# A change to a kernel

A Trainium2 kernel in raw Bass. Each change is traced through the code before it is run; then its result is given, and at the end why.

## The inputs

The reference program's inputs, by name, type and shape:

~~~text
x: float32 [8, 112, 256]
ctx_1024: float32 [8, 375, 256]
mask_Bx1xS2_ik0: int32 [8, 1, 375]
L0_attn_in_proj_w: float32 [1024, 256]
L0_attn_conv_w: float32 [512, 1, 4]
L0_attn_conv_b: float32 [512]
L0_attn_x_proj_w: float32 [96, 512]
L0_attn_dt_head_w: float32 [512, 64]
L0_attn_dt_head_b: float32 [512]
L0_attn_out_proj_w: float32 [256, 512]
L0_attn_D: float32 [512]
L0_xattn_Wq: float32 [256, 256]
L0_xattn_bq: float32 [256]
L0_xattn_Wk: float32 [256, 256]
L0_xattn_bk: float32 [256]
L0_xattn_Wv: float32 [256, 256]
L0_xattn_bv: float32 [256]
L0_xattn_Wo: float32 [256, 256]
L0_xattn_bo: float32 [256]
L0_ffn_gate_w: float32 [8, 256]
L0_ffn_shared_gate: float32 [512, 256]
L0_ffn_shared_up: float32 [512, 256]
L0_ffn_shared_down: float32 [256, 512]
L0_ffn_r_gate: float32 [8, 512, 256]
L0_ffn_r_up: float32 [8, 512, 256]
L0_ffn_r_down: float32 [8, 256, 512]
~~~

## The kernel

This version passes the check below. Parts that the changes do not touch are left out, as marked.

~~~python
import numpy as np
import concourse.bass as bass
from concourse import mybir
from contextlib import ExitStack
B, L, DM = 8, 112, 256
DI, N, R, W = 512, 16, 64, 4
S2 = 375
H, DK = 16, 16
F, E = 512, 8
P = 128
C = DI // P
MC = DM // P
T = B * L
HT = T // 2
HL = L // 2
# ... lines 16 to 21 stand in the diff
ARENA = 21500
TURN = 8
LEAD = 2
# ... lines 25 to 28 left out
I32 = mybir.dt.int32
ALU = mybir.AluOpType
ACT = mybir.ActivationFunctionType
AX = mybir.AxisListType
def spread(ap, axis, n):
    a = ap.unsqueeze(axis)
    shape = list(a.shape)
    shape[axis] = n
    return a.broadcast_to(shape)
def decoder_kernel(nc, io, out):
    with ExitStack() as ctx:
        def sb(name, shape, dt=F32):
            return ctx.enter_context(nc.sbuf_tensor(name, shape, dt))
        def sem(name):
            return ctx.enter_context(nc.semaphore(name))
        bank = [ctx.enter_context(nc.psum_tensor(f"bank{i}", [P, 512], F32)) for i in range(8)]
        ident = sb("ident", [P, P])
        neg_ident = sb("neg_ident", [P, P])
        ones = sb("ones", [P, P])
# ... lines 48 to 58 left out
        step_gain = sb("step_gain", [P, L])
        conv_w = sb("conv_w", [P, C, W])
        vecs = sb("vecs", [P, 3, C])
# ... lines 62 to 72 stand in the diff
        def field(n):
            at_rec[0] += n
            return slice(at_rec[0] - n, at_rec[0])
        MASKS = N
# ... lines 77 to 83 stand in the diff
        ks_all = arena[:, 0:L * BN].rearrange("p (t n) -> p t n", t=L)
        m_g = sb("m_g", [P, C, N + 1, B])
        m_b = sb("m_b", [P, C, P])
        s_b = sb("s_b", [P, C, P])
        outer = sb("outer", [P, C, BN])
# ... lines 89 to 109 left out
        at = [0]
        def take(n):
            at[0] += n
            assert at[0] <= ARENA, at[0]
            return arena[:, at[0] - n:at[0]]
# ... lines 115 to 123 left out
        k_sq = take(L * B).rearrange("p (t b) -> p t b", b=B)
        ks_t = take(P)[0:L, :]
        kd_row = y_a[:, 0:LP].rearrange("p t c b -> p (t c b)")[:, 0:L * N].rearrange("p (t n) -> p t n", n=N)
        sp_a = x_in.rearrange("p c t b -> p (c t b)")[:, 0:HL * C * B]
        sp_e = x_in.rearrange("p c t b -> p (c t b)")[:, HL * C * B:2 * HL * C * B]
# ... lines 129 to 140 stand in the diff
        at[0] = 0
        y_g = take(C * T).rearrange("p (c b t) -> p c b t", c=C, b=B)
        prob_t = [y_g.rearrange("p c b t -> p (c b t)")[:, i * KC * 4 * L:(i + 1) * KC * 4 * L]
# ... lines 144 to 151 stand in the diff
        row_max = [take(P) for _ in range(2)]
        o_raw = take(4 * L).rearrange("p (g q) -> p g q", g=4)
        assert at[0] <= L * BN
        rec_flat = rec[:, :, :].rearrange("p t f -> p (t f)")
        k_t = [rec_flat[:, i * 4 * S2:(i + 1) * 4 * S2].rearrange("p (g s) -> p g s", g=4) for i in range(2)]
        v_at, v_n = 2 * 4 * S2, KC * H * 32
        v_t = [rec_flat[:, v_at + i * v_n:v_at + (i + 1) * v_n].rearrange("p (k h e) -> p k h e", k=KC, h=H) for i in range(2)]
        mask_f = rec_flat[:, v_at + 2 * v_n:v_at + 2 * v_n + S2]
        q_s = eps_a[:, :, :, :].rearrange("p t c b -> p (t c b)").rearrange("p (g t) -> p g t", g=4)
        mask_i = [sb(f"mask_i{i}", [P, S2], I32) for i in range(2)]
# ... lines 162 to 185 stand in the diff
        conv_ready, conv_step, x_ready = sem("conv_ready"), sem("conv_step"), sem("x_ready")
        lo_ready, lo_moved = sem("lo_ready"), sem("lo_moved")
        kq_ready, kq_moved = sem("kq_ready"), sem("kq_moved")
        dt_ready, sp_act, sp_dve = sem("dt_ready"), sem("sp_act"), sem("sp_dve")
        tab, row_done, row_moved = sem("tab"), sem("row_done"), sem("row_moved")
        kt_ready, kt_moved, sq_ready, sq_moved = sem("kt_ready"), sem("kt_moved"), sem("sq_ready"), sem("sq_moved")
        base_ready, err_ready, g_ready, y_saved = sem("base_ready"), sem("err_ready"), sem("g_ready"), sem("y_saved")
        e_copied, a_ready, mgm_ready = sem("e_copied"), sem("a_ready"), sem("mgm_ready")
        mg_ready, ur_ready, v_ready = sem("mg_ready"), sem("ur_ready"), sem("v_ready")
        trace1_ready, gram1_ready, spread_ready = sem("trace1_ready"), sem("gram1_ready"), sem("spread_ready")
        trace_ready, gram_ready, bd_ready = sem("trace_ready"), sem("gram_ready"), sem("bd_ready")
# ... lines 197 to 202 left out
        now_ready, ma0_ready = sem("now_ready"), sem("ma0_ready")
        att_in, ctx_in = sem("att_in"), [sem("ctx_in0"), sem("ctx_in1")]
        y_step, yb_half, yb_ready, proj_ready, qb_ready = sem("y_step"), sem("yb_half"), sem("yb_ready"), sem("proj_ready"), sem("qb_ready")
        h1_ready, h2_ready, ln, std_ready, x1_ready = sem("h1_ready"), sem("h2_ready"), sem("ln"), sem("std_ready"), sem("x1_ready")
        x1b_ready, x1t_ready, x1t_moved, x1t_copied = sem("x1b_ready"), sem("x1t_ready"), sem("x1t_moved"), sem("x1t_copied")
        kp_ready, kp_moved, vp_ready, vp_moved = sem("kp_ready"), sem("kp_moved"), sem("vp_ready"), sem("vp_moved")
        qp_ready, q_moved, q_copied, msk = sem("qp_ready"), sem("q_moved"), sem("q_copied"), sem("msk")
        qbd_ready, sc_ready, max_ready, mxt_ready = sem("qbd_ready"), sem("sc_ready"), sem("max_ready"), sem("mxt_ready")
        qa_ready, qmx_ready, st_ready, exp_ready = sem("qa_ready"), sem("qmx_ready"), sem("st_ready"), sem("exp_ready")
        pv_ready, o_copied, ot_ready, inv_ready, att_ready = sem("pv_ready"), sem("o_copied"), sem("ot_ready"), sem("inv_ready"), sem("att_ready")
        cleared = sem("cleared")
# ... lines 214 to 231 stand in the diff
                sp.dma_start(dst[:, :], io[name]).then_inc(const_in, 16)
            sp.dma_start(block_mask[:, :, :], io["c_bmask"]).then_inc(const_in, 16)
            sp.dma_start(pick[:, :], io["c_pick"]).then_inc(const_in, 16)
            sp.dma_start(spread_u[:, :], io["c_spread"]).then_inc(const_in, 16)
            sp.dma_start(tile_mask[:, :], io["c_tile"]).then_inc(const_in, 16)
            sp.dma_start(xt, io["xt"]).then_inc(pre_in, 16)
            sp.dma_start(w_in, io["w_in"]).then_inc(pre_in, 16)
            sp.dma_start(conv_w[:, :, :], io["conv_w"]).then_inc(const_in, 16)
            sp.dma_start(vecs[:, :, :], io["vecs"]).then_inc(const_in, 16)
            sp.dma_start(w_dt_lo, io["w_lo"]).then_inc(const_in, 16)
            sp.dma_start(w_k, io["w_k"]).then_inc(const_in, 16)
            sp.dma_start(w_q, io["w_q"]).then_inc(const_in, 16)
            sp.dma_start(w_dt, io["w_dt"]).then_inc(const_in, 16)
            sp.dma_start(w_out[:, :, :], io["w_out"]).then_inc(const_in, 16)
            sp.dma_start(bias_qk[:, :, :], io["bias_qk"]).then_inc(const_in, 16)
            sp.dma_start(bias_rows[:, :, :], io["bias_rows"]).then_inc(const_in, 16)
            sp.wait_ge(kt_moved, 1)
            sp.dma_start(ks_dram, ks_t).then_inc(k_out, 16)
            sp.wait_ge(k_out, 16)
            sp.wait_ge(sp_dve, 2 * 6)
            sp.wait_ge(row_moved, 4)
            sp.wait_ge(sq_moved, 2)
            for q in range(4):
# ... lines 255 to 272 stand in the diff
            sp.wait_ge(y_out, 16 * B)
        @block.tensor
        def _(pe):
            mm = nc.tensor.matmul
# ... lines 277 to 353 left out
            zeros = m_b[:, :, :].rearrange("p c n -> p (c n)")
# ... lines 355 to 451 left out
            def batch(b, par, loads, first=False, last=False):
                nxt = b + 1
                for g in range(4):
# ... lines 455 to 475 left out
                    if last:
                        pe.wait_ge(qa_ready, LEAD + b * 4 + (g + 1))
                    else:
                        pe.wait_ge(kp_moved, LEAD + nxt * 4 + (g + 1))
                    if g < 3:
                        turn_max(b, g + 1)
# ... lines 482 to 488 stand in the diff
            for k in range(KC):
                v_project(0, 0, k, bank[1 + k])
            pe.wait_ge(yb_ready, 1)
            pe.wait_ge(yb_half, 2)
# ... lines 493 to 499 left out
            def turn_rows(src, ready, done, first_bank):
                for b in range(B):
                    if ready is not None:
                        pe.wait_ge(ready, b + 1)
                    for m in range(MC):
                        last = nc.tensor.transpose(bank[first_bank + 2 * m + b // 4][:, (b % 4) * L:(b % 4 + 1) * L],
                                                   src[0:L, b, m * P:(m + 1) * P], ident[0:L, 0:L])
                    last.then_inc(done, 1)
# ... lines 508 to 537 left out
            turn_rows(x2, x2_ready, x2t_ready, 0)
            pe.wait_ge(x2t_moved, 2)
            pe.wait_ge(x2t_copied, 2)
            for b in range(B):
                for m in range(MC):
# ... lines 543 to 584 stand in the diff
            dve.wait_ge(const_in, 16 * 19)
            v.memset(x_in[:, :, 0:W - 1, :], 0.0).then_inc(zeroed, 1)
            v.memset(x_a[:, L:LP], 0.0).then_inc(zeroed, 1)
            v.memset(kq[:, L:LP, 0:B], 0.0).then_inc(zeroed, 1)
            v.memset(kq[:, 0:2, B:2 * B], 0.0).then_inc(zeroed, 1)
            v.memset(rec[:, L - 1, F_NEXT.start:F_TINY.start], 0.0).then_inc(zeroed, 1)
            v.memset(m_g[:, :, :, :], 0.0).then_inc(zeroed, 1)
            v.memset(m_b[:, :, :], 0.0).then_inc(zeroed, 1)
            v.memset(s_b[:, :, :], 0.0).then_inc(zeroed, 1)
# ... lines 594 to 600 left out
            for c in range(C):
# ... lines 602 to 610 left out
                for w in range(W):
                    win = x_in[:, c, w:w + L, :].rearrange("p t b -> p (t b)")
                    if w == 0:
                        ins = v.tensor_scalar(acc_c, win, conv_w[:, c, 0:1], None, ALU.mult)
                    else:
                        dve.wait_ge(conv_step, c * W + w)
                        ins = v.scalar_tensor_tensor(acc_c, win, conv_w[:, c, w:w + 1], acc_c, ALU.mult, ALU.add)
# ... lines 618 to 754 left out
            def layer_norm(src, src_ready, rows_per, dst, n, done):
                for b in range(B):
                    dve.wait_ge(src_ready, b // rows_per + 1)
                    v.bn_stats(stat[0:L, 6 * b:6 * b + 6], src[0:L, b, :]).then_inc(ln, 1)
                for b in range(B):
                    dve.wait_ge(ln, n * 17 + b + 1)
                    v.bn_aggr(mean_var[:, b, :], stat[0:L, 6 * b:6 * b + 6]).then_inc(ln, 1)
                dve.wait_ge(std_ready, n + 1)
                v.reciprocal(stat[0:L, 160:168], stat[0:L, 64:72]).then_inc(ln, 1)
                dve.wait_ge(ln, n * 17 + 17)
                for b in range(B):
                    v.tensor_scalar(dst[0:L, b, :], src[0:L, b, :], mean_var[:, b, 0:1], stat[0:L, 160 + b:161 + b],
                                    ALU.subtract, ALU.mult).then_inc(done, 1)
# ... lines 768 to 825 left out
            for c in range(C):
                v.scalar_tensor_tensor(y_g[:, c], x_a[:, 0:L, c, :].rearrange("p t b -> p b t"), vecs[:, 2, c:c + 1],
                                       y_a[:, 2:LP, c, :].rearrange("p t b -> p b t"), ALU.mult, ALU.add).then_inc(y_step, 1)
            dve.wait_ge(y_step, C)
            for c in range(2, C):
                ins = v.tensor_tensor(y_g[:, c], y_g[:, c], z_a[:, :, c, :].rearrange("p t b -> p b t"), ALU.mult)
            ins.then_inc(yb_ready, 1)
            v.tensor_scalar(q_bias, bias_qk[:, 0, :], DK ** -0.5, None, ALU.mult).then_inc(qb_ready, 1)
            dve.wait_ge(cleared, 4)
            prepare_mask(0, 0, 1)
            for g in range(4):
# ... lines 837 to 843 stand in the diff
                                xb[0:L, 2 * j:2 * j + 2, :], ALU.add).then_inc(h1_ready, 1)
            layer_norm(h1, h1_ready, 2, x1, 0, x1_ready)
            for hf in range(2):
                dve.wait_ge(x1t_ready, 4 * hf + 4)
                v.tensor_copy(x1t[:, 1, hf * HT:(hf + 1) * HT], bank[6 + hf][:, 0:HT]).then_inc(x1t_moved, 1)
            dve.wait_ge(qb_ready, 1)
            for hf in range(2):
                for g in range(2, 4):
                    dve.wait_ge(qp_ready, 4 * hf + g + 1)
                    v.tensor_scalar(q_s[:, g, hf * HT:(hf + 1) * HT], bank[4 * hf + g][:, 0:HT], DK ** -0.5,
                                    q_bias[:, g:g + 1], ALU.mult, ALU.add).then_inc(q_moved, 1)
# ... lines 855 to 864 left out
            def move_turned(dst, ready, moved):
                for hf in range(2):
                    dve.wait_ge(ready, 4 * hf + 4)
                    v.tensor_copy(dst[:, 1, hf * HT:(hf + 1) * HT], bank[2 + hf][:, 0:HT]).then_inc(moved, 1)
# ... lines 869 to 878 left out
            v.tensor_reduce(top_logit[0:L, :], logits, AX.X, ALU.max).then_inc(top, 1)
            dve.wait_ge(top, 1)
            v.tensor_tensor(lg[0:L], logits, spread(top_logit[0:L, :], 2, E), ALU.is_equal).then_inc(top, 1)
            dve.wait_ge(top, 2)
            v.tensor_tensor(lg[0:L], lg[0:L], spread(tie_rank[0:L, :], 1, B), ALU.mult).then_inc(top, 1)
            dve.wait_ge(top, 3)
# ... lines 885 to 918 stand in the diff
            act.wait_ge(const_in, 16 * 19)
            for c in range(C):
                act.wait_ge(conv_step, (c + 1) * W)
                a(x_a[:, 0:L, c, :], conv[:, c % 2, :].rearrange("p (t b) -> p t b", b=B), ACT.Silu,
                  bias=vecs[:, 0, c:c + 1]).then_inc(x_ready, 1)
            for n in range(2 * C):
                c, hf = n // 2, n % 2
                act.wait_ge(xz_ready, 2 * C + n + 1)
                a(z_a[:, hf * HL:(hf + 1) * HL, c, :], bank[n % 4][:, 0:HT].rearrange("p (t b) -> p t b", b=B),
                  ACT.Silu).then_inc(z_done, 1)
# ... lines 929 to 962 left out
            def move_turned(dst, ready, moved, first_bank):
                for hf in range(2):
                    act.wait_ge(ready, 4 * hf + 4)
                    nc.scalar.copy(dst[:, 0, hf * HT:(hf + 1) * HT], bank[first_bank + hf][:, 0:HT]).then_inc(moved, 1)
# ... lines 967 to 982 left out
            for hf in range(2):
                for g in range(2):
                    act.wait_ge(qp_ready, 4 * hf + g + 1)
                    a(q_s[:, g, hf * HT:(hf + 1) * HT], bank[4 * hf + g][:, 0:HT], ACT.Identity,
                      bias=q_bias[:, g:g + 1], scale=DK ** -0.5).then_inc(q_copied, 1)
            batch(0, first=True)
            with act.Fori(1, B) as b:
                batch(b)
            copy_values(B - 1)
            move_turned(at_t, att_t_ready, att_copied, 0)
            deviation(1)
# ... lines 994 to 1008 stand in the diff
            pool.wait_ge(zeroed, 12)
            pool.wait_ge(ks_in, 64)
            pool.wait_ge(row_moved, 4)
            pool.wait_ge(tab, 8)
            with pool.Fori(0, L // 2) as i:
                for par in range(2):
# ... lines 1015 to 1017 left out
                    nc.gpsimd.tensor_copy(now[par][:, 0:REC], rec[:, bass.ds(t, 1), :].rearrange("p o f -> p (o f)")).then_inc(now_ready, 1)
# ... lines 1019 to 1027 left out
                    nc.gpsimd.tensor_tensor(flat_m, flat_m, outer[:, 1:C, :], ALU.add).then_inc(ma_ready, 1)
# ... lines 1029 to 1031 left out
                nc.gpsimd.memset(v_t[par][:, :, :, DK:], 1.0).then_inc(cleared, 1)
                nc.gpsimd.memset(row_max[par], 0.0).then_inc(cleared, 1)
            for c in range(2):
# ... lines 1035 to 1045 stand in the diff
                nc.gpsimd.tensor_tensor(q_bd[g % 2], spread(q_s[:, g, bass.ds(b * L, L)], 1, 4),
                                        spread(head_rows, 2, L), ALU.mult).then_inc(qbd_ready, 1)
            def q_max_blocks(b, g, fresh=False):
                pool.wait_ge(qa_ready, LEAD + b * 4 + (g + 1))
                if not fresh:
                    pool.wait_ge(st_ready, LEAD + b * 4 * KC + KC * (g - 1))
# ... lines 1052 to 1068 left out
            nc.gpsimd.tensor_tensor(xb[0:L], x1[0:L], spread(bias_rows[0:L, 1, :], 1, B), ALU.add).then_inc(x1b_ready, 1)
            q_max_blocks(0, 0, fresh=True)
            batch(0, first=True)
# ... lines 1072 to 1088 stand in the diff
    small = np.zeros((P, 64), f)
    small[:, 0:8] = (p[:, None] % B == np.arange(B))
    small[:, 8:12] = (p[:, None] // 32 == np.arange(4))
    small[:, 16:32] = (p[:, None] // B == np.arange(N))
    small[:, 32:48] = NS_A * small[:, 16:32]
    mask_row, max_row = p % 32 == DK, p % 32 == DK + 1
    small[:, 48] = np.where(mask_row, NEG, np.where(max_row, 0.0, 1.0))
# ... lines 1096 to 1101 stand in the diff
    row_of = 32 * (np.arange(C * B) // B) + np.arange(C * B) % B
    pick = np.concatenate([p[:, None] == row_of, p[:, None] == row_of + B], 1).astype(f)
    return {
        "c_ident": np.eye(P, dtype=f), "c_neg": -np.eye(P, dtype=f), "c_ones": np.ones((P, P), f),
# ... lines 1106 to 1111 stand in the diff
    return w.reshape(-1, n, w.shape[-1]).transpose(1, 0, 2)
def _pad_heads(w):
# ... lines 1114 to 1119 stand in the diff
    i = {k.replace("L0_", ""): np.asarray(a) for k, a in inputs.items()}
    x = i["x"]
    xp = i["attn_x_proj_w"]
    bq, bk = _pad_heads(i["xattn_bq"]), _pad_heads(i["xattn_bk"])
    bq.reshape(H, 32)[:, DK] = DK ** 0.5
    bk.reshape(H, 32)[:, DK] = 1.0
    bk.reshape(H, 32)[:, DK + 1] = 1.0
    arrays = {
# ... lines 1128 to 1139 left out
        "wq": _chunks(_pad_heads(i["xattn_Wq"]).T),
        "wk": _chunks(_pad_heads(i["xattn_Wk"]).T),
        "wv": _chunks(i["xattn_Wv"].T),
        "wo": _chunks(i["xattn_Wo"].T),
# ... lines 1144 to 1152 stand in the diff
    sent, io = {}, {}
    for name, a in arrays.items():
        a = np.ascontiguousarray(a)
        sent[f"in_{name}"] = a
        io[name] = nc.dram_tensor(f"in_{name}", a.shape, mybir.dt.from_np(a.dtype), kind="ExternalInput").ap()
# ... lines 1158 to 1161 left out
~~~

## The check

Each version is built for the chip and then run in the instruction-level simulator with its race detector on. The run must end, and the outputs must be finite and agree with the reference within bounds. A version can fail by a data race, a semaphore race, a deadlock, NaN or inf, wrong values, a read of memory that it has not written, or a refusal by the build. The simulator fills memory that was never written with NaN and refuses most reads of bytes that still belong to an earlier tile. The race detector takes semaphore waits and drains, with what follows from them, as order. Queue order serves between TensorE's matmuls and transposes, except in the row-tile case below; on another engine it does not order a compute instruction's write after an earlier compute instruction's read, whatever the distance. It also counts as data races, when nothing orders them, two engines on one PSUM bank and 32-partition quadrant, reads included; two matmuls from different row tiles of one tiling mode into one bank and quadrant; and two Pool instructions in which different Q7 cores both read or both write the same 16 partitions, the cores being counted from each operand's start partition. A wait on an engine's compute instruction covers its earlier compute instructions. Most reads of SBUF or PSUM bytes last written under another tensor's name are refused, padding included.

## Change 1, to the kernel above

~~~diff
--- before.py
+++ after.py
@@ -16,6 +16,8 @@
 BN = B * N
 KC = 3
 KW = S2 // KC
+NT = (T + E * (P - 1)) // P
+EW = MC * 2 * F + C * DM
 LP = L + 2
 BETA = 0.9
 NS_A, NS_B, NS_C = 3.4445, -4.775, 2.0315
@@ -62,11 +64,21 @@
         bias_qk = sb("bias_qk", [P, 2, 4])
         bias_rows = sb("bias_rows", [P, 2, DM])
         w_out = sb("w_out", [P, C, DM])
-        x_a = sb("x_a", [P, LP, C, B])
-        z_a = sb("z_a", [P, L, C, B])
-        eps_a = sb("eps_a", [P, L, C, B])
-        y_a = sb("y_a", [P, LP, C, B])
-        kq = sb("kq", [P, LP, 2 * B])
+        tables = sb("tables", [P, E * EW])
+        t_at = [0]
+        def table(t, *dims):
+            n = int(np.prod(dims))
+            t_at[0] += t * n
+            flat = tables[:, t_at[0] - t * n:t_at[0]]
+            if len(dims) == 2:
+                return flat.rearrange("p (t c b) -> p t c b", t=t, c=dims[0])
+            return flat.rearrange("p (t n) -> p t n", t=t)
+        y_a = table(LP, C, B)
+        x_a = table(LP, C, B)
+        z_a = table(L, C, B)
+        kq = table(LP, 2 * B)
+        assert t_at[0] >= E // 2 * EW
+        eps_a = table(L, C, B)
         k_col = sb("k_col", [P, L])
         ks_col = sb("ks_col", [P, L])
         at_rec = [0]
@@ -77,7 +89,8 @@
         F_COL, F_TRACE, F_ROW, F_NEXT = field(1), field(N + 1), field(N), field(N)
         F_AK, F_TINY, F_KQ = field(1), field(1), field(2 * B)
         REC = at_rec[0]
-        rec = sb("rec", [P, L, REC])
+        rec = table(L, REC)
+        assert t_at[0] <= E * EW
         now_all = [sb(f"now{i}", [P, MASKS + REC + 2 * B]) for i in range(2)]
         now = [x[:, MASKS:] for x in now_all]
         arena = sb("arena", [P, ARENA])
@@ -129,12 +142,13 @@
         sp_u = xt.rearrange("p m t -> p (m t)")[:, 0:HL * C * B]
         sp_l = w_in.rearrange("p m t -> p (m t)")[:, 0:HL * C * B]
         at[0] = L * BN
+        wo = take(MC * DM).rearrange("p (m e) -> p m e", m=MC)
+        w_gate = take(MC * E).rearrange("p (m e) -> p m e", m=MC)
+        xb = take(B * DM).rearrange("p (b d) -> p b d", b=B)
+        shared_at = at[0]
         wq = take(MC * 512).rearrange("p (m e) -> p m e", m=MC)
         wk = take(MC * 512).rearrange("p (m e) -> p m e", m=MC)
         wv = take(MC * DM).rearrange("p (m e) -> p m e", m=MC)
-        wo = take(MC * DM).rearrange("p (m e) -> p m e", m=MC)
-        w_gate = take(MC * E).rearrange("p (m e) -> p m e", m=MC)
-        xb = take(B * DM).rearrange("p (b d) -> p b d", b=B)
         ctx_t = [take(MC * S2).rearrange("p (m s) -> p m s", m=MC) for _ in range(2)]
         stat = take(168)
         row_inv = take(H)
@@ -144,8 +158,9 @@
                   .rearrange("p (k q) -> p k q", k=KC) for i in range(2)]
         x1t = take(MC * T).rearrange("p (m t) -> p m t", m=MC)
         x1 = take(B * DM).rearrange("p (b d) -> p b d", b=B)
+        att = take(B * DM).rearrange("p (b d) -> p b d", b=B)
         h1 = take(B * DM).rearrange("p (b d) -> p b d", b=B)
-        att = take(B * DM).rearrange("p (b d) -> p b d", b=B)
+        hid_at = at[0] - B * DM
         q_bd = [take(4 * L).rearrange("p (h q) -> p h q", h=4) for _ in range(2)]
         q_mx = [take(4 * L).rearrange("p (h q) -> p h q", h=4) for _ in range(2)]
         q_aug = [take(L) for _ in range(2)]
@@ -162,24 +177,40 @@
         q_bias = small[:, 60:64]
         x2 = xb
         at_t = x1t
-        x2t = q_s[:, 0:MC, :]
+        x2t = arena[:, 0:MC * T].rearrange("p (m t) -> p m t", m=MC)
         xs = att
         acc = x1
         lg, top_logit, top_rank = stat[:, 96:160].rearrange("p (b e) -> p b e", b=B), stat[:, 80:88], stat[:, 88:96]
         score = stat[:, 72:80]
         onehot = sb("onehot", [P, B, E])
-        xst = rec_flat[:, 0:MC * T].rearrange("p (m t) -> p m t", m=MC)
-        hid = rec_flat[:, MC * T:MC * T + C * T].rearrange("p (c t) -> p c t", c=C)
-        gate = arena[:, 0:2 * HT].rearrange("p (u t) -> p u t", u=2)
-        z_flat = z_a[:, :, :, :].rearrange("p t c b -> p (t c b)")
-        wg = z_flat[:, 0:MC * F].rearrange("p (m f) -> p m f", m=MC)
-        wu = z_flat[:, MC * F:2 * MC * F].rearrange("p (m f) -> p m f", m=MC)
-        wd = y_a[:, 0:2 * C * DM // (C * B)].rearrange("p t c b -> p (t c b)").rearrange("p (s c d) -> p s c d", s=2, c=C)
-        wg2 = x_a[:, 0:32].rearrange("p t c b -> p (t c b)").rearrange("p (m f) -> p m f", m=MC)
-        wu2 = x_a[:, 32:64].rearrange("p t c b -> p (t c b)").rearrange("p (m f) -> p m f", m=MC)
-        wg_s, wu_s = [wg, wg2], [wu, wu2]
-        fin = x_a[:, 64:72].rearrange("p t c b -> p (t c b)")
-        stat3 = x_a[:, 80:82].rearrange("p t c b -> p (t c b)")
+        shared = arena[:, shared_at:shared_at + EW]
+        wg = shared[:, 0:MC * F].rearrange("p (m f) -> p m f", m=MC)
+        wu = shared[:, MC * F:2 * MC * F].rearrange("p (m f) -> p m f", m=MC)
+        wd = shared[:, 2 * MC * F:EW].rearrange("p (c d) -> p c d", c=C)
+        hid = arena[:, hid_at:hid_at + C * T].rearrange("p (c t) -> p c t", c=C)
+        gate = arena[:, MC * T:MC * T + 2 * HT].rearrange("p (u t) -> p u t", u=2)
+        w_r = tables[:, :].rearrange("p (e w f) -> p e w f", e=E, f=F)
+        rows_in = [arena[:, MC * T + 2 * HT + i * DM:MC * T + 2 * HT + (i + 1) * DM] for i in range(2)]
+        x1t_flat = x1t.rearrange("p m t -> p (m t)")
+        rows_t = [x1t_flat[:, i * DM:(i + 1) * DM] for i in range(2)]
+        hid_t = [x1t_flat[:, 2 * DM + i * F:2 * DM + (i + 1) * F] for i in range(2)]
+        silu_r = [m_b[:, :, :].rearrange("p c n -> p (c n)"), s_b[:, :, :].rearrange("p c n -> p (c n)")]
+        hid_r = [outer[:, :, :].rearrange("p c n -> p (c n)"), w_out[:, 0:2, :].rearrange("p c n -> p (c n)")]
+        y_r = [w_out[:, 2, :], w_out[:, 3, :]]
+        route_c = sb("route_c", [P, 112])
+        before_e, tile_start, tile_no, digit = (route_c[:, 0:64], route_c[:, 64:72], route_c[:, 72:72 + NT],
+                                                route_c[:, 96:96 + NT])
+        earlier = sb("earlier", [P, L])
+        route = arena[:, hid_at + C * T:hid_at + C * T + 512]
+        r_tot, r_pre, r_pos = route[:, 0:64], route[:, 64:128], route[:, 128:192]
+        r_cmp, r_tri = route[:, 192:256], route[:, 256:320]
+        r_end_cmp = route[:, 320:320 + NT * E]
+        r_cnt, r_tiles, r_base, r_end, r_slot = (route[:, 432 + 8 * i:440 + 8 * i] for i in range(5))
+        r_tile = route[:, 472:472 + NT]
+        slot_i = sb("slot_i", [P, B], I32)
+        expert_i = sb("expert_i", [P, 2], I32)
+        rows_dram = nc.dram_tensor("rows_dram", [NT * P, DM], F32, kind="Internal").ap()
+        out_dram = nc.dram_tensor("out_dram", [NT * P, DM], F32, kind="Internal").ap()
         const_in, pre_in, k_out, ks_in = sem("const_in"), sem("pre_in"), sem("k_out"), sem("ks_in")
         zeroed = sem("zeroed")
         xz_ready, x_moved, z_done = sem("xz_ready"), sem("x_moved"), sem("z_done")
@@ -214,18 +245,23 @@
         att_t_ready, att_moved, att_copied = sem("att_t_ready"), sem("att_moved"), sem("att_copied")
         wo_ready, x2_ready, x2t_ready, x2t_moved, x2t_copied = sem("wo_ready"), sem("x2_ready"), sem("x2t_ready"), sem("x2t_moved"), sem("x2t_copied")
         lg_ready, top, score_ready, xs_ready = sem("lg_ready"), sem("top"), sem("score_ready"), sem("xs_ready")
-        xst_ready, xst_moved, xst_copied = sem("xst_ready"), sem("xst_moved"), sem("xst_copied")
-        ffn_in = [sem("ffn_in0"), sem("ffn_in1")]
+        shared_in, routed_in, rows_zero, rows_out = sem("shared_in"), sem("routed_in"), sem("rows_zero"), sem("rows_out")
+        count_ready, route_step, route_ready = sem("count_ready"), sem("route_step"), sem("route_ready")
         gate_ready, up_ready, silu_ready, hid_ready = sem("gate_ready"), sem("up_ready"), sem("silu_ready"), sem("hid_ready")
-        down_ready, acc_ready, ln3, std3_ready = sem("down_ready"), sem("acc_ready"), sem("ln3"), sem("std3_ready")
-        y_ready, y_out, fin_free = sem("y_ready"), sem("y_out"), sem("fin_free")
+        down_ready, acc_ready = sem("down_ready"), sem("acc_ready")
+        rows_in_ready = [sem("rows_in0"), sem("rows_in1")]
+        turned, turned_moved, rg_ready, ru_ready = sem("turned"), sem("turned_moved"), sem("rg_ready"), sem("ru_ready")
+        rsilu_ready, rhid_ready, rht_ready, rht_moved = sem("rsilu_ready"), sem("rhid_ready"), sem("rht_ready"), sem("rht_moved")
+        ry_ready, ry_moved, tile_out, back_in = sem("ry_ready"), sem("ry_moved"), [sem("tile_out0"), sem("tile_out1")], [sem(f"back_in{b}") for b in range(B)]
+        sum_ready, y_ready, y_out = sem("sum_ready"), sem("y_ready"), sem("y_out")
         block = ctx.enter_context(nc.Block())
         @block.sync
         def _(sp):
             for s in (mb_ready, wbd_ready, pbd_ready, sb_ready, y_saved, w_ready, ma0_ready,
                       kp_ready, kp_moved, vp_ready, vp_moved, msk, qbd_ready, sc_ready, max_ready, mxt_ready,
                       qa_ready, qmx_ready, st_ready, exp_ready, pv_ready, o_copied, ot_ready, inv_ready, att_ready,
-                      down_ready, fin_free, hid_ready, acc_ready):
+                      turned, turned_moved, rsilu_ready, rhid_ready, rht_ready, rht_moved, ry_ready, ry_moved,
+                      rg_ready, ru_ready):
                 sp.sem_inc(s, LEAD)
             for dst, name in ((ident, "c_ident"), (neg_ident, "c_neg"), (ones, "c_ones"),
                               (block_ones, "c_block"), (small, "c_small"), (step_gain, "c_gain")):
@@ -255,18 +291,33 @@
                 n = L // 4
                 sp.dma_start(ks_all[:, q * n:(q + 1) * n, :],
                              ks_dram[q * n:(q + 1) * n, :].partition_broadcast(P)).then_inc(ks_in, 16)
+            sp.dma_start(route_c[:, :], io["c_route"]).then_inc(att_in, 16)
+            sp.dma_start(earlier[:, :], io["c_earlier"]).then_inc(att_in, 16)
+            sp.dma_start(rows_dram, io["c_zero"]).then_inc(rows_zero, 16)
             for dst, name in ((wq, "wq"), (wk, "wk"), (wv, "wv"), (wo, "wo"), (w_gate, "w_gate")):
                 sp.dma_start(dst, io[name]).then_inc(att_in, 16)
             sp.dma_start(xb[0:L], io["x"].rearrange("b t d -> t b d")).then_inc(att_in, 16)
             for b in range(2):
                 sp.dma_start(ctx_t[b], io["ctx_t"][b]).then_inc(ctx_in[b], 16)
                 sp.dma_start(mask_i[b][:, :], io["mask"][b].partition_broadcast(P)).then_inc(ctx_in[b], 16)
+            sp.wait_ge(yb_half, 2)
+            sp.wait_ge(yb_ready, 1)
+            for e in range(E // 2):
+                sp.dma_start(tables[:, e * EW:(e + 1) * EW], io["w_r"][e]).then_inc(routed_in, 16)
             for b in range(2, B):
                 sp.wait_ge(kp_ready, LEAD + (b - 1) * 4)
                 sp.wait_ge(vp_ready, LEAD + (b - 1) * KC)
                 sp.wait_ge(msk, LEAD + (b - 1) * 3)
                 sp.dma_start(ctx_t[b % 2], io["ctx_t"][b]).then_inc(ctx_in[b % 2], 16)
                 sp.dma_start(mask_i[b % 2][:, :], io["mask"][b].partition_broadcast(P)).then_inc(ctx_in[b % 2], 16)
+            sp.wait_ge(kp_ready, LEAD + B * 4)
+            sp.wait_ge(vp_ready, LEAD + B * KC)
+            sp.dma_start(shared, io["w_shared"]).then_inc(shared_in, 16)
+            sp.wait_ge(pv_ready, LEAD + B * 4)
+            sp.wait_ge(qa_ready, LEAD + B * 4)
+            sp.wait_ge(qbd_ready, LEAD + B * 4)
+            for e in range(E // 2, E):
+                sp.dma_start(tables[:, e * EW:(e + 1) * EW], io["w_r"][e]).then_inc(routed_in, 16)
             for b in range(B):
                 sp.wait_ge(y_ready, b + 1)
                 sp.dma_start(out[b], h1[0:L, b, :]).then_inc(y_out, 16)
@@ -482,7 +533,7 @@
                     elif not last:
                         turn_max(nxt, 0)
             pe.wait_ge(y_saved, LEAD + LP)
-            pe.wait_ge(att_in, 16 * 6)
+            pe.wait_ge(att_in, 16 * 8)
             pe.wait_ge(ctx_in[0], 32)
             for g in range(4):
                 k_project(0, 0, g, bank[4 + g])
@@ -543,42 +594,84 @@
                     last = mm(bank[4][0:L, b * E:(b + 1) * E], x2t[:, m, b * L:(b + 1) * L], w_gate[:, m, :],
                               start=(m == 0), stop=(m == MC - 1))
             last.then_inc(lg_ready, 1)
-            turn_rows(xs, xs_ready, xst_ready, 0)
-            def expert(n, s, src):
-                for f in range(C):
-                    for hf in range(2):
-                        k = f * 2 + hf
-                        if k < 2:
-                            pe.wait_ge(hid_ready, LEAD + n * 8 + 0)
-                        else:
-                            pe.wait_ge(hid_ready, LEAD + n * 8 + (k - 1))
+            pe.wait_ge(top, 5)
+            one_hot = onehot[0:L].rearrange("p b e -> p (b e)")
+            mm(bank[5][0:L, 0:B * E], earlier[0:L, :], one_hot, start=True, stop=True).then_inc(count_ready, 1)
+            mm(bank[6][:, 0:B * E], ones[0:L, :], one_hot, start=True, stop=True).then_inc(count_ready, 1)
+            pe.wait_ge(shared_in, 16)
+            for f in range(C):
+                for hf in range(2):
+                    k = f * 2 + hf
+                    if k >= 2:
+                        pe.wait_ge(hid_ready, k - 1)
+                    for weights, to, ready in ((wg, bank[k % 2], gate_ready), (wu, bank[2 + k % 2], up_ready)):
                         for m in range(MC):
-                            last = mm(bank[k % 2][:, 0:HT], wg_s[s][:, m, f * P:(f + 1) * P],
-                                      src[:, m, hf * HT:(hf + 1) * HT], start=(m == 0), stop=(m == MC - 1))
-                        last.then_inc(gate_ready, 1)
-                        for m in range(MC):
-                            last = mm(bank[2 + k % 2][:, 0:HT], wu_s[s][:, m, f * P:(f + 1) * P],
-                                      src[:, m, hf * HT:(hf + 1) * HT], start=(m == 0), stop=(m == MC - 1))
-                        last.then_inc(up_ready, 1)
-                pe.wait_ge(hid_ready, LEAD + n * 8 + 8)
-                for b in range(B):
-                    if b < 2:
-                        pe.wait_ge(acc_ready, LEAD + n * 8 + 0)
-                    else:
-                        pe.wait_ge(acc_ready, LEAD + n * 8 + (b - 1))
-                    for c in range(C):
-                        last = mm(bank[4 + b % 2][0:L, 0:DM], hid[:, c, b * L:(b + 1) * L], wd[:, s, c, :],
-                                  start=(c == 0), stop=(c == C - 1))
-                    last.then_inc(down_ready, 1)
-            pe.wait_ge(xst_moved, 2)
-            pe.wait_ge(xst_copied, 2)
-            pe.wait_ge(ffn_in[0], 48)
-            expert(0, 0, x2t)
-            with pe.Fori(0, E // 2) as i:
-                pe.wait_ge(ffn_in[1], (i + 1) * 48)
-                expert(i * 2 + 1, 1, xst)
-                pe.wait_ge(ffn_in[0], (i + 2) * 48)
-                expert(i * 2 + 2, 0, xst)
+                            last = mm(to[:, 0:HT], weights[:, m, f * P:(f + 1) * P],
+                                      x2t[:, m, hf * HT:(hf + 1) * HT], start=(m == 0), stop=(m == MC - 1))
+                        last.then_inc(ready, 1)
+            pe.wait_ge(route_ready, 1)
+            for b in range(B):
+                if b == 0:
+                    pe.wait_ge(hid_ready, 7)
+                if b == B // 2 - 1:
+                    pe.wait_ge(hid_ready, 8)
+                if b >= 2:
+                    pe.wait_ge(acc_ready, b - 1)
+                for c in range(C):
+                    last = mm(bank[4 + b % 2][0:L, 0:DM], hid[:, c, b * L:(b + 1) * L], wd[:, c, :],
+                              start=(c == 0), stop=(c == C - 1))
+                last.then_inc(down_ready, 1)
+            def turn_in(par, j, loads):
+                pe.wait_ge(rows_in_ready[par], 16 * loads)
+                pe.wait_ge(turned_moved, LEAD + j)
+                for m in range(MC):
+                    last = nc.tensor.transpose(bank[7][:, m * P:(m + 1) * P], rows_in[par][:, m * P:(m + 1) * P], ident[:, :])
+                last.then_inc(turned, 1)
+            def gate_up(par, j, turn):
+                pe.wait_ge(turned_moved, LEAD + j + 1)
+                pe.wait_ge(rhid_ready, LEAD + j - 1)
+                e = (experts[par] >> (turn * 3)) & (E - 1)
+                for first_w, to, ready in ((0, bank[par], rg_ready), (MC, bank[2 + par], ru_ready)):
+                    for m in range(MC):
+                        last = mm(to[:, :], rows_t[par][:, m * P:(m + 1) * P],
+                                  w_r[:, bass.ds(e, 1), first_w + m, :].rearrange("p o f -> p (o f)"),
+                                  start=(m == 0), stop=(m == MC - 1))
+                    last.then_inc(ready, 1)
+            def turn_hidden(par, j):
+                pe.wait_ge(rhid_ready, LEAD + j + 1)
+                pe.wait_ge(rht_moved, LEAD + j)
+                for c in range(C):
+                    last = nc.tensor.transpose(bank[4][:, c * P:(c + 1) * P], hid_r[par][:, c * P:(c + 1) * P], ident[:, :])
+                last.then_inc(rht_ready, 1)
+            def down(par, j, turn):
+                pe.wait_ge(rht_moved, LEAD + j + 1)
+                pe.wait_ge(ry_moved, LEAD + j - 1)
+                e = (experts[par] >> (turn * 3)) & (E - 1)
+                for c in range(C):
+                    last = mm(bank[5 + par][:, 0:DM], hid_t[par][:, c * P:(c + 1) * P],
+                              w_r[:, bass.ds(e, 1), 2 * MC + c // 2, (c % 2) * DM:(c % 2 + 1) * DM].rearrange("p o f -> p (o f)"),
+                              start=(c == 0), stop=(c == C - 1))
+                last.then_inc(ry_ready, 1)
+            def tile(par, j, turn, loads):
+                gate_up(par, j, turn)
+                turn_hidden(1 - par, j - 1)
+                turn_in(1 - par, j + 1, loads)
+                down(1 - par, j - 1, turn if par == 1 else turn - 1)
+            pe.wait_ge(acc_ready, B)
+            turn_in(0, 0, 1)
+            pe.wait_ge(routed_in, 16 * E)
+            pe.wait_ge(route_ready, 2)
+            experts = [pe.value_load(expert_i[0:1, u:u + 1], min_val=0, max_val=E ** (NT // 2) - 1) for u in range(2)]
+            gate_up(0, 0, 0)
+            turn_in(1, 1, 1)
+            with pe.Fori(0, NT // 2 - 1) as i:
+                tile(1, i * 2 + 1, i, i + 2)
+                tile(0, i * 2 + 2, i + 1, i + 2)
+            gate_up(1, NT - 1, NT // 2 - 1)
+            turn_hidden(0, NT - 2)
+            down(0, NT - 2, NT // 2 - 1)
+            turn_hidden(1, NT - 1)
+            down(1, NT - 1, NT // 2 - 1)
         @block.vector
         def _(dve):
             v = nc.vector
@@ -837,7 +930,7 @@
                 move_k(0, 0, g, bank[4 + g])
             for k in range(KC):
                 move_v(0, 0, k, bank[1 + k])
-            dve.wait_ge(att_in, 16 * 6)
+            dve.wait_ge(att_in, 16 * 8)
             for j in range(B // 2):
                 dve.wait_ge(proj_ready, 2 * j + 2)
                 v.tensor_tensor(h1[0:L, 2 * j:2 * j + 2, :], bank[j][0:L, :].rearrange("p (b d) -> p b d", b=2),
@@ -885,34 +978,61 @@
             v.tensor_reduce(top_rank[0:L, :], lg[0:L], AX.X, ALU.max).then_inc(top, 1)
             dve.wait_ge(top, 4)
             v.tensor_tensor(onehot[0:L], lg[0:L], spread(top_rank[0:L, :], 2, E), ALU.is_equal).then_inc(top, 1)
-            dve.wait_ge(score_ready, 1)
+            def by(ap, n=B):
+                return ap.rearrange("p (b e) -> p b e", b=n)
+            step = [0]
+            def after(ins):
+                ins.then_inc(route_step, 1)
+                step[0] += 1
+                dve.wait_ge(route_step, step[0])
+            dve.wait_ge(count_ready, 2)
+            after(v.tensor_copy(r_tot, bank[6][:, 0:B * E]))
+            v.tensor_reduce(r_cnt, by(r_tot).rearrange("p b e -> p e b"), AX.X, ALU.add).then_inc(route_step, 1)
+            v.memset(r_pre[:, 0:E], 0.0).then_inc(route_step, 1)
+            step[0] += 2
+            dve.wait_ge(route_step, step[0])
+            after(v.tensor_tensor(by(r_cmp, E), spread(r_cnt, 2, E), spread(tile_start, 1, E), ALU.is_gt))
+            after(v.tensor_reduce(r_tiles, by(r_cmp, E), AX.X, ALU.add))
+            after(v.tensor_tensor(by(r_tri, E), spread(r_tiles, 1, E), by(before_e, E), ALU.mult))
+            after(v.tensor_reduce(r_base, by(r_tri, E), AX.X, ALU.add))
+            for b in range(1, B):
+                after(v.tensor_tensor(r_pre[:, b * E:(b + 1) * E], r_pre[:, (b - 1) * E:b * E], r_tot[:, (b - 1) * E:b * E], ALU.add))
+            after(v.scalar_tensor_tensor(by(r_pre), spread(r_base, 1, B), float(P), by(r_pre), ALU.mult, ALU.add))
+            after(v.tensor_tensor(r_pos[0:L, :], bank[5][0:L, 0:B * E], r_pre[0:L, :], ALU.add))
+            after(v.tensor_tensor(by(r_pos)[0:L], by(r_pos)[0:L], onehot[0:L], ALU.mult))
+            after(v.tensor_reduce(r_slot[0:L, :], by(r_pos)[0:L], AX.X, ALU.add))
+            v.tensor_copy(slot_i[0:L, :], r_slot[0:L, :]).then_inc(route_ready, 1)
+            after(v.tensor_tensor(r_end, r_base, r_tiles, ALU.add))
+            after(v.tensor_tensor(by(r_end_cmp, NT), spread(r_end, 1, NT), spread(tile_no, 2, E), ALU.is_le))
+            after(v.tensor_reduce(r_tile, by(r_end_cmp, NT), AX.X, ALU.add))
+            after(v.tensor_scalar(r_tile, r_tile, float(E - 1), None, ALU.min))
+            after(v.tensor_tensor(r_tile, r_tile, digit, ALU.mult))
+            after(v.tensor_reduce(r_cnt[:, 0:2], r_tile.rearrange("p (k u) -> p u k", u=2), AX.X, ALU.add))
+            v.tensor_copy(expert_i[:, :], r_cnt[:, 0:2]).then_inc(route_ready, 1)
+            for k in range(8):
+                f, hf = k // 2, k % 2
+                dve.wait_ge(up_ready, k + 1)
+                dve.wait_ge(silu_ready, k + 1)
+                v.tensor_tensor(hid[:, f, hf * HT:(hf + 1) * HT], bank[2 + k % 2][:, 0:HT], gate[:, k % 2, :],
+                                ALU.mult).then_inc(hid_ready, 1)
             for b in range(B):
-                v.tensor_scalar(xs[0:L, b, :], x2[0:L, b, :], score[0:L, b:b + 1], None, ALU.mult).then_inc(xs_ready, 1)
-            move_turned(xst, xst_ready, xst_moved)
-            def expert(n, shared):
-                for k in range(8):
-                    f, hf = k // 2, k % 2
-                    dve.wait_ge(up_ready, n * 8 + (k + 1))
-                    dve.wait_ge(silu_ready, n * 8 + (k + 1))
-                    if k == 0:
-                        dve.wait_ge(down_ready, LEAD + n * 8)
-                    v.tensor_tensor(hid[:, f, hf * HT:(hf + 1) * HT], bank[2 + k % 2][:, 0:HT], gate[:, k % 2, :],
-                                    ALU.mult).then_inc(hid_ready, 1)
-                for b in range(B):
-                    dve.wait_ge(down_ready, LEAD + n * 8 + (b + 1))
-                    if shared:
-                        ins = v.tensor_tensor(acc[0:L, b, :], bank[4 + b % 2][0:L, 0:DM], x2[0:L, b, :], ALU.add)
-                    else:
-                        dve.wait_ge(acc_ready, LEAD + n * 8 - (7 - b))
-                        ins = v.scalar_tensor_tensor(acc[0:L, b, :], bank[4 + b % 2][0:L, 0:DM],
-                                                     onehot[0:L, b, bass.ds(n - 1, 1)], acc[0:L, b, :], ALU.mult, ALU.add)
-                    ins.then_inc(acc_ready, 1)
-            dve.wait_ge(top, 5)
-            expert(0, True)
-            with dve.Fori(1, E + 1) as n:
-                expert(n, False)
-            dve.wait_ge(acc_ready, LEAD + 9 * 8)
-            layer_norm(acc, x2_ready, 1, h1, 2, y_ready)
+                dve.wait_ge(down_ready, b + 1)
+                v.tensor_tensor(acc[0:L, b, :], bank[4 + b % 2][0:L, 0:DM], x2[0:L, b, :], ALU.add).then_inc(acc_ready, 1)
+            def routed_tile(par, j):
+                dve.wait_ge(ru_ready, LEAD + j + 1)
+                dve.wait_ge(rsilu_ready, LEAD + j + 1)
+                dve.wait_ge(rht_ready, LEAD + j - 1)
+                v.tensor_tensor(hid_r[par], bank[2 + par][:, :], silu_r[par], ALU.mult).then_inc(rhid_ready, 1)
+                dve.wait_ge(rht_ready, LEAD + j + 1)
+                dve.wait_ge(ry_ready, LEAD + j - 1)
+                v.tensor_copy(hid_t[par], bank[4][:, :]).then_inc(rht_moved, 1)
+            with dve.Fori(0, NT // 2) as i:
+                routed_tile(0, i * 2)
+                routed_tile(1, i * 2 + 1)
+            for b in range(B):
+                dve.wait_ge(back_in[b], 16)
+                v.tensor_tensor(acc[0:L, b, :], acc[0:L, b, :], att[0:L, b, :], ALU.add).then_inc(sum_ready, 1)
+            layer_norm(acc, sum_ready, 1, h1, 2, y_ready)
         @block.scalar
         def _(act):
             a = nc.scalar.activation
@@ -994,15 +1114,47 @@
             move_turned(x2t, x2t_ready, x2t_copied, 0)
             act.wait_ge(top, 1)
             a(score[0:L, :], top_logit[0:L, :], ACT.Sigmoid).then_inc(score_ready, 1)
-            move_turned(xst, xst_ready, xst_copied, 0)
-            with act.Fori(0, E + 1) as n:
-                for k in range(8):
-                    act.wait_ge(gate_ready, n * 8 + (k + 1))
-                    if k >= 2:
-                        act.wait_ge(hid_ready, LEAD + n * 8 + (k - 1))
-                    else:
-                        act.wait_ge(hid_ready, LEAD + n * 8)
-                    a(gate[:, k % 2, :], bank[k % 2][:, 0:HT], ACT.Silu).then_inc(silu_ready, 1)
+            act.wait_ge(x2_ready, B)
+            act.wait_ge(score_ready, 1)
+            for b in range(B):
+                a(xs[0:L, b, :], x2[0:L, b, :], ACT.Copy, scale=score[0:L, b:b + 1]).then_inc(xs_ready, 1)
+            for k in range(8):
+                act.wait_ge(gate_ready, k + 1)
+                if k >= 2:
+                    act.wait_ge(hid_ready, k - 1)
+                a(gate[:, k % 2, :], bank[k % 2][:, 0:HT], ACT.Silu).then_inc(silu_ready, 1)
+            def move_rows(par, j):
+                act.wait_ge(turned, LEAD + j + 1)
+                act.wait_ge(ru_ready, LEAD + j - 1)
+                nc.scalar.copy(rows_t[par], bank[7][:, 0:DM]).then_inc(turned_moved, 1)
+            def silu_rows(par, j):
+                act.wait_ge(rg_ready, LEAD + j + 1)
+                act.wait_ge(rhid_ready, LEAD + j - 1)
+                a(silu_r[par], bank[par][:, :], ACT.Silu).then_inc(rsilu_ready, 1)
+            def move_out(par, j, stored):
+                act.wait_ge(ry_ready, LEAD + j + 1)
+                if stored is not None:
+                    act.wait_ge(tile_out[par], 16 * stored)
+                nc.scalar.copy(y_r[par], bank[5 + par][:, 0:DM]).then_inc(ry_moved, 1)
+            move_rows(0, 0)
+            silu_rows(0, 0)
+            move_rows(1, 1)
+            silu_rows(1, 1)
+            move_rows(0, 2)
+            move_out(0, 0, None)
+            silu_rows(0, 2)
+            move_rows(1, 3)
+            move_out(1, 1, None)
+            with act.Fori(1, NT // 2 - 1) as i:
+                silu_rows(1, i * 2 + 1)
+                move_rows(0, i * 2 + 2)
+                move_out(0, i * 2, i)
+                silu_rows(0, i * 2 + 2)
+                move_rows(1, i * 2 + 3)
+                move_out(1, i * 2 + 1, i)
+            silu_rows(1, NT - 1)
+            move_out(0, NT - 2, NT // 2 - 1)
+            move_out(1, NT - 1, NT // 2 - 1)
             deviation(2)
         @block.gpsimd
         def _(pool):
@@ -1035,11 +1187,6 @@
                 pool.wait_ge(y_step, c + 1)
                 nc.gpsimd.tensor_tensor(y_g[:, c], y_g[:, c], z_a[:, :, c, :].rearrange("p t b -> p b t"),
                                         ALU.mult).then_inc(yb_half, 1)
-            pool.wait_ge(yb_half, 2)
-            pool.wait_ge(yb_ready, 1)
-            pool.dma_start(wg_s[0], io["w_g"][0]).then_inc(ffn_in[0], 16)
-            pool.dma_start(wu_s[0], io["w_u"][0]).then_inc(ffn_in[0], 16)
-            pool.dma_start(wd[:, 0], io["w_d"][0]).then_inc(ffn_in[0], 16)
             def q_blocks(b, g, fresh=False):
                 if not fresh:
                     pool.wait_ge(sc_ready, LEAD + b * H + 4 * (g - 1))
@@ -1072,17 +1219,34 @@
             with pool.Fori(1, B - 1) as b:
                 batch(b)
             batch(B - 1, last=True)
-            with pool.Fori(0, E // 2) as i:
-                for u in range(2):
-                    s = (1 + u) % 2
-                    if u == 0:
-                        pool.wait_ge(down_ready, LEAD + i * 2 * B)
-                    else:
-                        pool.wait_ge(down_ready, LEAD + (i * 2 + 1) * B)
-                    e = i * 2 + (1 + u)
-                    pool.dma_start(wg_s[s], io["w_g"][bass.ds(e, 1)].rearrange("o p m f -> (o p) m f")).then_inc(ffn_in[s], 16)
-                    pool.dma_start(wu_s[s], io["w_u"][bass.ds(e, 1)].rearrange("o p m f -> (o p) m f")).then_inc(ffn_in[s], 16)
-                    pool.dma_start(wd[:, s], io["w_d"][bass.ds(e, 1)].rearrange("o p c d -> (o p) c d")).then_inc(ffn_in[s], 16)
+            pool.wait_ge(rows_zero, 16)
+            pool.wait_ge(route_ready, 1)
+            for b in range(B):
+                pool.wait_ge(xs_ready, b + 1)
+                pool.indirect_dma_start(rows_dram, bass.IndirectOffsetOnAxis(ap=slot_i[0:L, b:b + 1], axis=0),
+                                        xs[0:L, b, :], None).then_inc(rows_out, 16)
+            pool.wait_ge(rows_out, 16 * B)
+            def load_rows(par, j):
+                pool.dma_start(rows_in[par], rows_dram[bass.ds(j * P, P), :]).then_inc(rows_in_ready[par], 16)
+            def store_rows(par, j):
+                pool.wait_ge(ry_moved, LEAD + j + 1)
+                pool.dma_start(out_dram[bass.ds(j * P, P), :], y_r[par]).then_inc(tile_out[par], 16)
+            load_rows(0, 0)
+            load_rows(1, 1)
+            with pool.Fori(0, NT // 2 - 1) as i:
+                pool.wait_ge(turned, LEAD + i * 2 + 1)
+                load_rows(0, i * 2 + 2)
+                pool.wait_ge(turned, LEAD + i * 2 + 2)
+                load_rows(1, i * 2 + 3)
+                store_rows(0, i * 2)
+                store_rows(1, i * 2 + 1)
+            store_rows(0, NT - 2)
+            store_rows(1, NT - 1)
+            for par in range(2):
+                pool.wait_ge(tile_out[par], 16 * (NT // 2))
+            for b in range(B):
+                pool.indirect_dma_start(att[0:L, b, :], None, out_dram,
+                                        bass.IndirectOffsetOnAxis(ap=slot_i[0:L, b:b + 1], axis=0)).then_inc(back_in[b], 16)
 def _constants():
     f = np.float32
     p = np.arange(P)
@@ -1096,6 +1260,11 @@
     small[:, 49] = np.where(mask_row, -NEG, np.where(max_row, 1.0, 0.0))
     small[:, 50] = EPS
     small[:, 52:60] = E - np.arange(E)
+    route = np.zeros((P, 112), f)
+    route[:, 96:96 + NT] = E ** (np.arange(NT) // 2)
+    route[:, 0:64] = (np.arange(E)[None, :] < np.arange(E)[:, None]).reshape(-1)
+    route[:, 64:72] = P * np.arange(E)
+    route[:, 72:72 + NT] = np.arange(NT)
     gain = np.float64(BETA) ** -np.arange(L)
     block = (p[:, None] % B == p[None, :] % B).astype(f)
     used = p[:, None] % 32 < B
@@ -1106,6 +1275,7 @@
         "c_block": block, "c_small": small, "c_bmask": block.reshape(P, N, B),
         "c_pick": pick, "c_spread": (used & (p[:, None] % 32 == p[None, :] % B)).astype(f),
         "c_tile": (used & (p[:, None] % 32 == np.arange(B))).astype(f),
+        "c_route": route, "c_earlier": (p[:, None] < np.arange(L)).astype(f), "c_zero": np.zeros((NT * P, DM), f),
         "c_gain": np.broadcast_to(gain, (P, L)).astype(f),
     }
 def _chunks(w, n=P):
@@ -1114,6 +1284,8 @@
     out = np.zeros((H, 32) + w.shape[1:], w.dtype)
     out[:, :DK] = w.reshape((H, DK) + w.shape[1:])
     return out.reshape((H * 32,) + w.shape[1:])
+def _expert(gate, up, down):
+    return np.concatenate([_chunks(w.T).reshape(P, -1) for w in (gate, up, down)], axis=1)
 def kernel(**inputs):
     import concourse.bacc as bacc
     from concourse.bass_utils import run_bass_kernel_spmd as run
@@ -1144,9 +1316,8 @@
         "w_gate": _chunks(i["ffn_gate_w"].T),
         "ctx_t": i["ctx_1024"].transpose(0, 2, 1).reshape(B, MC, P, S2).transpose(0, 2, 1, 3),
         "mask": i["mask_Bx1xS2_ik0"].reshape(B, S2),
-        "w_g": np.stack([_chunks(w.T) for w in [i["ffn_shared_gate"], *i["ffn_r_gate"]]]),
-        "w_u": np.stack([_chunks(w.T) for w in [i["ffn_shared_up"], *i["ffn_r_up"]]]),
-        "w_d": np.stack([_chunks(w.T) for w in [i["ffn_shared_down"], *i["ffn_r_down"]]]),
+        "w_shared": _expert(i["ffn_shared_gate"], i["ffn_shared_up"], i["ffn_shared_down"]),
+        "w_r": np.stack([_expert(*w) for w in zip(i["ffn_r_gate"], i["ffn_r_up"], i["ffn_r_down"])]),
         **_constants(),
     }
     nc = bacc.Bacc("TRN2", target_bir_lowering=False, num_devices=1)
~~~

### Trace

Step 1. Hunks in order.
- Constants: NT, EW added.
- Tables: y_a, x_a, z_a, kq, eps_a and rec become views of `tables`.
- Arena: wo, w_gate, xb move to the front; att and h1 swap.
- Views: x2t, hid, gate, rows_in, rows_t, hid_t, silu_r, hid_r, y_r, route; new tensors route_c, earlier, slot_i, expert_i; two DRAM buffers.
- Semaphores: about 30 added, 8 removed; LEAD list changed.
- SP: three early loads, then shared and routed weights in two halves.
- PE: count matmuls (banks 5, 6), shared expert (0-5), routed pipeline (0-7).
- DVE, ACT, Pool: routing, pipeline stages, scatter, row loads and stores, gather.
- Host: route constants, packed weights.

Step 2. Sizes. T = 896, so NT = (896 + 1016)//128 = 14, which is even. EW = 2048 + 1024 = 3072, and `tables` has 24576 words. y_a 0-3648, x_a -7296, z_a -10880, kq -12704: the assert at 12288 holds. eps_a ends at 16288. With the printed fields REC = 1+17+16+16+1+1+16 = 68, so rec ends at 23904, inside. Space: tables 98304 B plus arena 86000 B is 184304 B; the printed smaller tensors bring it to roughly 207000 B against about 212,800 B. Growth is 672 + 234 words, about 3.6 KB. Tensors in lines 48-58 and 89-109 are left out, so the total cannot be formed; this remains a risk.

Step 3. Arena. After 14336: wo 512, w_gate 16, xb 2048, so shared_at = 16912 and shared ends at 19984. Under it lie wq, wk, wv and 512 words of ctx_t[0]; stat begins at 20972. Can the load land early? `sp.wait_ge(kp_ready, LEAD + B * 4)` and the vp_ready wait follow the last projections, and PE issued the q projections earlier. The reordered buffers cover the same union as before, loaded at the same point.

Step 4. Lower arena. x1t 3584-5376, x1 -7424, att -9472, h1 -11520. hid is 9472-13056, over h1, q_bd and part of q_mx; route is 13056-13568, its last used column 13541, inside row_max[0]. DVE writes them after count_ready; PE got there after x2_ready and its own attention reads. x2t 0-1792 and gate 1792-2688 cover prob_t, consumed by then. rows_in 2688-3200 lies in the old y_g. x1t_flat uses 1536 of 1792 words. These are disjoint.

Step 5. Weight halves. Experts 0-3 fill 0-12288 after yb_half 2 and yb_ready 1. The final reads of x_a, y_a and z_a carry or precede those increments, and kq served the finished recurrence. Experts 4-7 overwrite q_s, k_t, v_t and mask_f. PE's last k_t and v_t reads end by pv_ready; Pool's q_s reads by qbd_ready; DVE's q_s reads for q_aug by qa_ready. The exact lines for the last two are partly left out, but printed `LEAD + b * 4 + (g + 1)` gives qa_ready 32 increments. All views bear the name `tables`, so no name clash arises.

Step 6. Do removed Pool waits matter? Pool dropped yb_half 2 and yb_ready 1, which gated its own weight DMA. SP now has both. Later q_s reads depend on q moves made by DVE after yb_ready; that Pool wait is not printed.

Step 7. att_in gains route_c and earlier: eight loads, and both printed waits become 16 * 8. Other waiters, if any, are left out.

Step 8. Routing arithmetic. `earlier[s,t] = s < t` counts earlier tokens in a batch; ones gives totals on 128 partitions. r_cmp tests cnt > 128i, giving ceil(cnt/128). before_e[e,e'] = e' < e gives base. r_pre = prefix + 128*base, so slots are unique. Tile 13 of a short list gets min(8, 7) = 7, a legal expert, on zero rows. Packed values stay under 8^7 = 2097152, exact in fp32. Same-engine reads each follow a route_step wait; the reduce/memset pair advances step by two and waits for 3. slot_i is published by route_ready 1, expert_i by 2.

Step 9. Shared expert. At k = 2 PE waits hid_ready 1; at k = 7, 6. hid_ready no longer has LEAD and no wait adds it. Down b = 0 needs 7 (k = 6 is f 3, half 0); b = 3 waits 8, before b = 4 reads half 1. Bank 5 held counts: route_ready 1 follows r_pos, so PE's b = 1 write is ordered. Bank 4 logits were consumed earlier.

Step 10. Routed PE order: in0, gu0, in1, then gu1, th0, in2, down0; gu2, th1, in3, down1. The trip i = 5 does gu11, th10, in12, down10, gu12, th11, in13, down11; the tail is gu13, th12, down12, th13, down13. Turns: tile 2i+1 uses i, and down of 2i uses i; in the other call down 2i+1 uses turn-1 = i. Load counts i+2 match both parities.

Step 11. ACT order: move0, silu0, move1, silu1, move2, out0, silu2, move3, out1, then silu3, move4, out2, silu4, move5, out3. Does this block? Pool i = 0 waits turned 3 and 4, loads 2 and 3, then stores 0 and 1 after ry_moved. ACT out2 needs tile_out[0] 16, given by store 0. DVE j = 0 blocks after its multiply for th0, which PE issues after gu1; of rhid, gu1 needs LEAD only. Last: stored = 6 before tiles 12 and 13, final Pool wait 112. No cycle appears.

Step 12. Reuse. Banks 0-3: rhid LEAD+j-1 covers j-2 for both silu and multiply. Bank 4: rht_moved LEAD+j. Banks 5/6: ry_moved LEAD+j-1. Bank 7: turned_moved LEAD+j. rows_t waits ru_ready, hid_r waits rht_ready, hid_t waits ry_ready, y_r waits tile_out. The sync-engine LEAD increments precede const_in loads that the engines wait for. `acc` is read again by DVE without a direct acc_ready wait; PE's `acc_ready, B` precedes ru_ready, so order follows.

Step 13. DMA semaphores. rows_in_ready and tile_out have one load in flight per parity, as the DMA page of the Trainium skill requires for partial waits. routed_in and rows_out are waited only at full totals. Scatters wait rows_zero; loads wait rows_out 128; gathers wait all 14 stores, and each has its own back_in. Scatter rows are unique, which that page also requires.

Step 14. Operands. Row tiles: lhsT [128,128], rhs [128,512], one bank. Down picks w = 4 + c//2, half c%2, matching the (4, 256) packing. Sources of transposes are 128 rows, zero-filled. ACT.Copy with a per-partition scale, and shift-and-mask of a loaded register, are plausible; the Trainium skill does not say that the builder refuses either. m_b, s_b, outer and w_out are free, though uses of `zeros` are left out.

Step 15. No printed line gives a fault. The riskiest access is the second-half weight load over q_s and rec, closed by `sp.wait_ge(qbd_ready, LEAD + B * 4)` with its two neighbours. What remains is SBUF space and builder handling of dynamic operands. The forecast is a pass.

Verdict before the run: it passes the check (chance of passing: 77 in 100).

### Result

The version passed the check.

## Why change 1 passed

A near version failed with a semaphore race:

~~~text
SemaphoreRace: DVE (I-3020) waits for semaphore $241 back_in >= 16, which can be met by Pool (I-3772) (incremented it to 16) and also by Pool (I-3793) (incremented it to 128): on hardware the wait may pass after either.
~~~

From that version to this one (the hunks that bear on the fault; 7 others are left out):

~~~diff
--- before.py
+++ after.py
@@ -252,5 +253,5 @@
         turned, turned_moved, rg_ready, ru_ready = sem("turned"), sem("turned_moved"), sem("rg_ready"), sem("ru_ready")
         rsilu_ready, rhid_ready, rht_ready, rht_moved = sem("rsilu_ready"), sem("rhid_ready"), sem("rht_ready"), sem("rht_moved")
-        ry_ready, ry_moved, tile_out, back_in = sem("ry_ready"), sem("ry_moved"), [sem("tile_out0"), sem("tile_out1")], sem("back_in")
+        ry_ready, ry_moved, tile_out, back_in = sem("ry_ready"), sem("ry_moved"), [sem("tile_out0"), sem("tile_out1")], [sem(f"back_in{b}") for b in range(B)]
         sum_ready, y_ready, y_out = sem("sum_ready"), sem("y_ready"), sem("y_out")
         block = ctx.enter_context(nc.Block())
@@ -1026,5 +1031,5 @@
                 routed_tile(1, i * 2 + 1)
             for b in range(B):
-                dve.wait_ge(back_in, 16 * (b + 1))
+                dve.wait_ge(back_in[b], 16)
                 v.tensor_tensor(acc[0:L, b, :], acc[0:L, b, :], att[0:L, b, :], ALU.add).then_inc(sum_ready, 1)
             layer_norm(acc, sum_ready, 1, h1, 2, y_ready)
@@ -1242,5 +1247,5 @@
             for b in range(B):
                 pool.indirect_dma_start(att[0:L, b, :], None, out_dram,
-                                        bass.IndirectOffsetOnAxis(ap=slot_i[0:L, b:b + 1], axis=0)).then_inc(back_in, 16)
+                                        bass.IndirectOffsetOnAxis(ap=slot_i[0:L, b:b + 1], axis=0)).then_inc(back_in[b], 16)
 def _constants():
     f = np.float32
~~~

The near version broke in the last exchange. Pool issues eight row gathers back to back, none waiting for another, while DVE consumes `att` one batch at a time.

In the near version all eight incremented one semaphore, `sem("back_in")`, and DVE waited `dve.wait_ge(back_in, 16 * (b + 1))`. The message names DVE (I-3020) waiting for 16, which Pool (I-3772) meets by reaching 16 and Pool (I-3793) also meets by reaching 128. Since 128 is 8 × 16, these are likely the first and the eighth gather.

The rule comes from the message and from the Trainium skill's DMA page. Each of 16 engines posts its own +1, so later gathers' early completions can fill the count before the first has landed. A wait is safe when each increment that it does not count is ordered after the wait or after the increments that it counts; the gathers have no such order, so a shared semaphore would be safe only at their full total.

This version creates eight semaphores with `[sem(f"back_in{b}") for b in range(B)]`. Each gather does `.then_inc(back_in[b], 16)` and DVE waits `dve.wait_ge(back_in[b], 16)`, so exactly one DMA can meet each wait. `rows_in_ready` and `tile_out` count cumulatively but keep one transfer per parity in flight; `rows_out` is waited only at its full 128. Stale `att` rows on a chip from the near version: not run.

The trace in hindsight. Step 13 decided it: it notes that the gathers "each has its own back_in", and separates one-in-flight counters from those waited at full totals. That is the fault the near version had.

Recounted: rec ends at 23904, `shared` at 19984, route's last used word is 13541, the final `tile_out` wait is 112, 30 semaphores added and 8 removed.

Steps 2, 5, 6, 7 and 14 rested partly on left-out lines, and step 14 also guessed at the builder. The pass settles the SBUF space, the shift-and-mask expert index and `ACT.Copy` with a per-partition scale for the build and simulator. Step 15 ranked the second-half weight load as riskiest, although the known near failure lay in the gathers.

To carry over. When a change issues several DMAs without waiting between them and a consumer takes them one at a time, check that each has its own semaphore. A shared one is sound only when each increment that a wait does not count is ordered after that wait or after the increments that it counts; with no such order, it must be waited at the full total.
